# A change to a kernel

A Trainium2 kernel in raw Bass for eight cores. Each change is traced through the code before it is run; then its result is given, and at the end why.

## The inputs

From the reference program:

~~~python
kernel_name = 'mk_decoder_preln_d2_seqx_r8_732a14'
~~~

The reference program's inputs, by name, type and shape, before any split over the cores:

~~~text
x: float32 [8, 256, 128]
ctx_768: float32 [8, 512, 96]
L0_attn_Wqkv: float32 [128, 384]
L0_attn_Wproj: float32 [128, 128]
L0_attn_lambda_q1: float32 [64]
L0_attn_lambda_k1: float32 [64]
L0_attn_lambda_q2: float32 [64]
L0_attn_lambda_k2: float32 [64]
L0_xattn_Wq: float32 [128, 128]
L0_xattn_bq: float32 [128]
L0_xattn_Wk: float32 [96, 128]
L0_xattn_bk: float32 [128]
L0_xattn_Wv: float32 [96, 128]
L0_xattn_bv: float32 [128]
L0_xattn_Wo: float32 [128, 128]
L0_xattn_bo: float32 [128]
L0_ffn_w1: float32 [512, 128]
L0_ffn_b1: float32 [512]
L0_ffn_w2: float32 [128, 512]
L0_ffn_b2: float32 [128]
L1_attn_Wq: float32 [128, 128]
L1_attn_Wk: float32 [128, 128]
L1_attn_Wv: float32 [128, 128]
L1_attn_Wo: float32 [128, 128]
L1_xattn_Wq: float32 [128, 128]
L1_xattn_bq: float32 [128]
L1_xattn_Wk: float32 [96, 128]
L1_xattn_bk: float32 [128]
L1_xattn_Wv: float32 [96, 128]
L1_xattn_bv: float32 [128]
L1_xattn_W1: float32 [128, 256]
L1_xattn_b1: float32 [256]
L1_xattn_W2: float32 [256, 128]
L1_xattn_b2: float32 [128]
L1_ffn_w_gate: int32 [384, 128]
L1_ffn_w_up: int32 [384, 128]
L1_ffn_w_down: int32 [128, 384]
~~~

## The kernel

This version passes the check below. Parts that the changes do not touch are left out, as marked.

~~~python
import math
from contextlib import ExitStack
import numpy as np
import concourse.bass as bass
from concourse import mybir
F32 = mybir.dt.float32
BF16 = mybir.dt.bfloat16
I32 = mybir.dt.int32
ALU = mybir.AluOpType
ACT = mybir.ActivationFunctionType
AX = mybir.AxisListType
NCORES = 8
P = 128
B, S, D = 8, 256, 128
SC, DC = 512, 96
HD = 8
TILES = S // P
LN_EPS = 1e-5
EPS = 1e-6
SCALE = 1.0 / math.sqrt(HD)
LAMBDA_INIT = 0.8 - 0.6 * math.exp(-0.3 * 1)
MASKED = -1e30
NPART = 3
Q_PARTS = (0, 1, 2, 0, 1, 0)
K_PARTS = (0, 1, 0, 1, 0, 2)
Q_RUNS = ((0, 0, 3), (3, 0, 2), (5, 0, 1))
K_RUNS = ((0, 0, 2), (2, 0, 2), (4, 0, 1), (5, 2, 1))
STACK = len(Q_PARTS) * HD
ROWS = STACK + NPART
VW = 32
QH, KVH = 32, 8
# ... lines 32 to 38 left out
WARM = dict(a0=42, c0=8, a1=48, c1=28)
W_A0 = dict(qk=0, v=320, ident=384, proj=512, projp=640, end=768)
COL = dict(c0q=0, c0k=1, c1q=2, c1k=3, f1=4, m1=8)
ROW = dict(c0v=0, c0o=1, f1=2, c1v=3, m2=4)
class Config:
    pass
def attention_config(kind):
# ... lines 46 to 48 left out
    c.key_tiles = SC // P if kind == "cross" else S // P
# ... lines 50 to 108 left out
def build_program(nc):
# ... lines 110 to 112 left out
    ctx_all = dram_in("ctx_all", [B, DC, SC])
# ... lines 114 to 126 left out
    with ctx:
# ... lines 128 to 131 left out
        def sems(prefix, names):
            return {n: sem(f"{prefix}_{n}") for n in names.split()}
        def scratch(name, shape, dt):
            return nc.dram_tensor(name, shape, dt, kind="Internal").ap()
        ps = ctx.enter_context(nc.psum_tensor("ps", [P, 8, 512], F32))
# ... lines 137 to 149 left out
        pair = sb("pair", [P, 2, 2, 4, HD])
        mx = sb("mx", [P, 64])
        m_parts = sb("m_parts", [P, 2, NPART * 16], BF16)
# ... lines 153 to 159 left out
        sq = sb("sq", [P, TILES, D])
# ... lines 161 to 163 left out
        stage = sb("stage", [P, 2 * (B * S * D // P + (B - 1) * SC)], BF16)
        q_stage, k_stage = stage[0:STACK, 0:QH * S], stage[0:STACK, QH * S:(QH + KVH) * S]
        qs, ks_a0 = sb("qs", [P, QH * S], BF16), sb("ks_a0", [P, KVH * S], BF16)
        qc, ks_a1 = sb("qc", [P, 16 * S], BF16), qs[:, 16 * S:32 * S]
        ks_c = sb("ks_c", [P, 16 * SC], BF16)
        q_stack = dict(a0=qs, c0=qc, a1=qs[:, 0:16 * S], c1=qc)
        k_stack = dict(a0=ks_a0, c0=ks_c, a1=ks_a1, c1=ks_c)
        vaug = dict(a0=sb("v_a0", [P, 16, VW]), c0=sb("v_c", [P, 64, VW]), a1=sb("v_a1", [P, 32, VW]))
        vaug["c1"] = vaug["c0"]
        v_nat = sb("v_nat", [P, TILES, 64])
        parts = dict(a0=sb("parts_a0", [P, 3, NPART, S], BF16), ck=sb("parts_ck", [P, 2, NPART, SC], BF16),
                     qk=sb("parts_qk", [P, 2, NPART, S], BF16))
        rest = dict(a0=sb("rest_a0", [P, 3, S]), ck=sb("rest_ck", [P, 2, SC]), qk=sb("rest_qk", [P, 2, S]))
# ... lines 177 to 191 left out
        alpha = sb("alpha", [P, FH1 + D])
        ones = sb("ones", [P, P])
        ctxT = sb("ctxT", [DC, SC])
        NX = B * S * D // P
        chk = stage[:, :].bitcast(F32)
        diag = sq
        both = sb("both", [P, 3])
        bounds = sb("bounds", [P, 5])
        safe = sb("safe", [P, 1], I32)
        o_own, x_gen = (hid[:, i, :].rearrange("p (t d) -> p t d", d=D) for i in range(2))
# ... lines 202 to 210 stand in the diff
        NORM = "own mv sd xn tp xT"
# ... lines 212 to 220 stand in the diff
        KV = " q_in k_in v_in"
        ATT_MAX = " s_mm s_max m_split m_tp m_ev row0 row1 row2 row3"
        late_att = sems("late", ATT + ATT_MAX)
        att = dict(a0=sems("a0", ATT + KV + ATT_MAX + " order order_late o_add"), **{k: late_att | sems(k, KV) for k in ("c0", "a1", "c1")})
        TAIL = "o_tp o_ev mm mm_ev mm2 add"
        tail_a0 = sems("tail_a0", TAIL)
        late_tail = sems("tail", TAIL)
        tail = dict(a0=(tail_a0, 0), c0=(late_tail, 0), a1=(late_tail, 1), c1=(late_tail, 2))
        ffn = sems("ffn", "up act hid out add")
        ffn_base = dict(f1=(0, 0, 0), c1=(4, 4, 1), f2=(6, 6, 2))
        prep = sems("prep", "lam_sum lam_exp abs alpha alpha_ev f1 f2")
        hyp = sems("hyp", "v e")
        flag_of = sems("flag", "gram both mm safe")
        gen = sems("gen", "turn scan x ctx mm h low l k_st k_in verdict v")
        TURN = {what: i + 1 for i, what in enumerate(("scores", "seen", "clip", "exp", "p", "tp", "pT", "av", "o"))}
# ... lines 236 to 240 left out
        cfg = dict(a0=attention_config("causal"), c0=attention_config("cross"),
                   a1=attention_config("hyper"), c1=attention_config("cross"))
        cfg["a0"].before = dict.fromkeys(("steps", "groups", "fills", "units", "maxed"), 0)
        before = dict(cfg["a0"].before)
        for k in ("c0", "a1", "c1"):
# ... lines 246 to 253 left out
        def split_max(eng, op, A, c, u, count):
            n = c.unit_cols
            src, pt, left = mx[:, u * n:(u + 1) * n], m_parts[:, u % 2, 0:NPART * n].rearrange("p (a n) -> p a n", n=n), m_rest[:, u % 2, 0:n]
            op.tensor_copy(pt[:, 0, :], src).then_inc(A["m_split"], 1)
            eng.wait_ge(A["m_split"], 4 * count - 3)
            op.tensor_tensor(left, src, pt[:, 0, :], ALU.subtract).then_inc(A["m_split"], 1)
            eng.wait_ge(A["m_split"], 4 * count - 2)
            op.tensor_copy(pt[:, 1, :], left).then_inc(A["m_split"], 1)
            eng.wait_ge(A["m_split"], 4 * count - 1)
            op.tensor_tensor(pt[:, 2, :], left, pt[:, 1, :], ALU.subtract).then_inc(A["m_split"], 1)
        def reordered(u, v):
# ... lines 265 to 270 stand in the diff
            def keep_warm(b, count):
                for _ in range(count):
                    nc.tensor.matmul(bank(b), identb[:, :], mask_qk[:, :, :].rearrange("p a b -> p (a b)"), start=True, stop=True)
            def norm_pe(k, r=0):
                N, base = norm[k]
                n = base + r
                pe.wait_ge(N["xn"], TILES * (n + 1))
                for j in range(TILES):
                    last = nc.tensor.transpose(bank(7)[:, j * P:(j + 1) * P], xn[:, j, :], ident)
                last.then_inc(N["tp"], 1)
                pe.wait_ge(N["xT"], n + 1)
            def project_a0(r=0):
                J = split_a0
                for i in range(2):
                    nc.tensor.matmul(bank(i)[:, 0:S], wa0[:, i * P:(i + 1) * P], xT[:, :], start=True, stop=True)\
                        .then_inc(J["mm"], 1)
                nc.tensor.matmul(bank(2)[0:64, 0:S], wa0[:, 256:320], xT[:, :], start=True, stop=True).then_inc(J["mm"], 1)
# ... lines 288 to 290 left out
                last.then_inc(J["v_mm"], 1)
            def project_ctx(i, b):
                J = split_ck
                nc.tensor.matmul(bank(b), w_ctx[:, 2 * i * D:(2 * i + 1) * D], ctxT[:, :], start=True, stop=True)\
                    .then_inc(J["mm"], 1)
                for kt in range(SC // P):
                    last = nc.tensor.matmul(bank(b + 1)[:, kt * P:(kt + 1) * P], ctxT[:, kt * P:(kt + 1) * P],
                                            w_ctx[:, (2 * i + 1) * D:(2 * i + 2) * D], start=True, stop=True)
                last.then_inc(J["v_mm"], 1)
            def project_query(k, r=0):
                w = (w_c0 if k == "c0" else w_c1)[:, 0:D]
                J, _ = split_q[k]
                nc.tensor.matmul(bank(0)[:, 0:S], w, xT[:, :], start=True, stop=True).then_inc(J["mm"], 1)
            def score_fill(k, f, n=STACK):
                c = cfg[k]
                o, q, kk = bank(4 + f % 2), q_stack[k][0:n, :], k_stack[k][0:n, :]
                if c.kind == "cross":
                    h, qt = divmod(f, TILES)
                    return nc.tensor.matmul(o, q[:, h * S + qt * P:h * S + (qt + 1) * P], kk[:, h * SC:(h + 1) * SC],
# ... lines 310 to 324 left out
            def scores(k, t):
                c = cfg[k]
                slot, q, kk = ps[:, 2 * (t % 2):2 * (t % 2) + 2, :], q_stack[k][:, :], k_stack[k][:, :]
                if c.kind == "cross":
                    flat = slot.rearrange("p a n -> p (a n)")
                    for kt in range(c.key_tiles):
                        last = nc.tensor.matmul(flat[:, kt * S:(kt + 1) * S], kk[:, t * SC + kt * P:t * SC + (kt + 1) * P],
                                                q[:, t * S:(t + 1) * S], start=True, stop=True)
                    return last
                for j in range(2):
                    h, o = 2 * t + j, slot[:, j, :]
                    qh = q[:, h * S:(h + 1) * S]
                    if c.kind == "hyper":
# ... lines 338 to 340 left out
                        continue
# ... lines 342 to 362 left out
                        else:
                            block_, first = (h // 4) * 2 + kt, (j % 2) * 512
                            rhs = pr[:, first:first + S] if kt == 0 else pr[:, first + S:first + S + P]
                            o = o if kt == 0 else av[32 * j:32 * j + 32, P:S]
                        last = nc.tensor.matmul(o, vaug[k][:, block_, :], rhs, start=(kt == 0), stop=(kt == c.key_tiles - 1),
                                                skip_group_check=True)
                return last
            def attention_pe(k, r=0):
                c, A = cfg[k], att[k]
                f0, t0, g0, u0 = counts(k, r)
                row = [A[f"row{u}"] for u in range(4)] if c.has_max else []
# ... lines 374 to 381 stand in the diff
                        if k == "a0" and i in (6, 12, 18):
                            pe.wait_ge(A["order_late"], 3 * r + i // 6)
                        if i >= 2:
                            pe.wait_ge(A["s_max"], f0 + i - 1)
                        score_fill(k, i, P if r == 0 else STACK).then_inc(A["s_mm"], 1)
                        if i < c.unit_fills + c.lead:
                            keep_warm(6, 1 if k == "a0" else 2 if i >= c.unit_fills else 1)
                    elif what == "max_turn":
                        pe.wait_ge(A["m_split"], 4 * (u0 + i + 1))
                        if max_turned:
                            pe.wait_ge(A["m_ev"], max_turned)
# ... lines 393 to 396 left out
                        nc.tensor.matmul(bank(7)[0:NPART * n, S:S + P], m_parts[:, i % 2, 0:NPART * n], identb[:, :],
                                         start=True, stop=True, skip_group_check=True).then_inc(A["m_tp"], 1)
                    elif what == "step":
                        if c.has_max and i == 0:
                            keep_warm(6, c.warm)
                        if c.has_max and i % c.unit_steps == 0:
                            pe.wait_ge(row[i // c.unit_steps], 16 * (r + 1 + c.before["maxed"]))
# ... lines 404 to 430 left out
            def tail_pe(k, r=0):
                (T, base), A, c = tail[k], att[k], cfg[k]
                n = base + r
# ... lines 434 to 437 left out
                if k == "c1":
                    return
                wt = dict(a0=wa0[:, W_A0["proj"]:W_A0["proj"] + D], c0=w_c0[:, D:2 * D], a1=w_h[:, 3, :])[k]
# ... lines 441 to 443 left out
                last.then_inc(T["mm"], 1)
# ... lines 445 to 461 left out
            def mlp_pe(k, src, w1, w2, tiles):
                for ht in range(tiles):
                    nc.tensor.matmul(bank(ht)[:, 0:S], w1[:, ht * P:(ht + 1) * P], src, start=True, stop=True)\
# ... lines 465 to 473 left out
            def hyper_split_pe():
                J = split_a1
                for i in range(2):
                    nc.tensor.matmul(bank(4 + i)[:, 0:S], w_h[:, i, :], xT[:, :], start=True, stop=True).then_inc(J["mm"], 1)
# ... lines 478 to 480 left out
                last.then_inc(J["v_mm"], 1)
                for i in range(2):
                    pe.wait_ge(J["sq"], i + 1)
                    nc.tensor.matmul(bank(i)[:, 0:S], head_sum, sq_sb[:, i, :], start=True, stop=True).then_inc(J["sum"], 1)
            def alphas_pe():
                pe.wait_ge(prep["abs"], 1)
                pe.wait_ge(ini["ones"], 1)
# ... lines 488 to 492 left out
            def flag_pe():
# ... lines 494 to 497 left out
                sources += [chk[0:DC, NX + i * P:NX + (i + 1) * P] for i in range((B - 1) * SC // P)]
                sources += [ctxT[:, i * P:(i + 1) * P] for i in range(SC // P)]
                sources += [wa0[:, i * P:(i + 1) * P] for i in (0, 1, 2, W_A0["proj"] // P)]
                sources += [w_ctx[:, 0:D], w_c0[:, 0:D]]
                for i, x in enumerate(sources):
# ... lines 503 to 505 left out
            def flag_sums_pe():
                pe.wait_ge(flag_of["both"], 1)
                nc.tensor.matmul(bank(5)[:, 0:3], ones[:, :], both[:, :], start=True, stop=True).then_inc(flag_of["mm"], 1)
            def general_pe():
                c, A = cfg["c0"], att["c0"]
                pe.wait_ge(A["o_nrm"], c.groups)
                for f in range(c.fills):
# ... lines 513 to 521 left out
                    for kt in range(c.key_tiles):
                        last = nc.tensor.matmul(bank(1)[:, 0:HD], pT_gen[:, kt * P:(kt + 1) * P],
                                                vaug["c0"][:, kt * 16 + h, 0:HD], start=(kt == 0), stop=(kt == c.key_tiles - 1))
                    last.then_inc(gen["turn"], 1)
                pe.wait_ge(gen["turn"], turn(c.fills - 1, "o"))
                for kt in range(c.key_tiles):
                    last = nc.tensor.matmul(bank(2)[:, 0:D], ones[:, :], vaug["c0"][:, kt * 16:(kt + 1) * 16, 0:HD],
                                            start=(kt == 0), stop=(kt == c.key_tiles - 1))
                last.then_inc(gen["turn"], 1)
                for r in range(1, B):
                    norm_pe("a0", r)
                    project_a0(r)
                    attention_pe("a0", r)
                    tail_pe("a0", r)
                    norm_pe("c0", r)
# ... lines 537 to 543 stand in the diff
                            pe.wait_ge(gen["scan"], 2 * ((r - 1) * c.fills + f))
                        score_fill("c0", f).then_inc(gen["scan"], 1)
                pe.wait_ge(gen["verdict"], 1)
                nc.tensor.matmul(bank(7)[:, 0:1], ones[:, :], nan_sum[:, :], start=True, stop=True).then_inc(gen["verdict"], 1)
                pe.wait_ge(gen["verdict"], 3)
                pe.wait_ge(gen["ctx"], 16 * B)
            pe.wait_ge(ld["a0"], 16)
            norm_pe("a0")
            project_a0()
            pe.wait_ge(ld["second"], 16 * 5)
            project_ctx(0, 4)
            pe.wait_ge(ini["identb"], 1)
            pe.wait_ge(ini["masks"], 2)
            pe.wait_ge(split_a0["l"], 3)
            keep_warm(0, WARM["a0"])
            pe.wait_ge(split_ck["low"], 2)
            pe.wait_ge(att["c0"]["v_in"], 1)
            pe.wait_ge(ini["rows"], 2)
            pe.wait_ge(ini["zeros"], 2)
# ... lines 563 to 567 left out
            pe.wait_ge(ini["zeros"], 4)
# ... lines 569 to 582 left out
            norm_pe("a1")
            hyper_split_pe()
            pe.wait_ge(att["a1"]["v_in"], 1)
            project_ctx(1, 4)
            keep_warm(6, WARM["a1"])
            pe.wait_ge(split_ck["low"], 4)
            pe.wait_ge(att["c1"]["v_in"], 1)
            attention_pe("a1")
            tail_pe("a1")
            norm_pe("c1")
            project_query("c1")
            keep_warm(6, WARM["c1"])
            attention_pe("c1")
            tail_pe("c1")
            pe.wait_ge(late_tail["o_ev"], 3)
            mlp_pe("c1", oT[:, :], w_c1[:, D:D + FHX], w_c1[:, D + FHX:].rearrange("p (t d) -> p t d", d=D), FHX // P)
# ... lines 599 to 602 left out
        def _(act):
            def norm_act(k, r=0):
                N, base = norm[k]
                n = base + r
                act.wait_ge(N["mv"], TILES * (n + 1))
                nc.scalar.activation(sd[:, :], mv[:, :, 1], ACT.Sqrt, bias=eps_col[:, 0:1]).then_inc(N["sd"], 1)
            def xT_act(k, r=0):
                N, base = norm[k]
                n = base + r
                act.wait_ge(N["tp"], n + 1)
                o, i = xT[:, :], bank(7)[:, 0:S]
                if k == "a0":
                    o, i = o.rearrange("f (p j) -> f j p", j=TILES), i.rearrange("f (j p) -> f j p", j=TILES)
                nc.scalar.activation(o, i, ACT.Copy).then_inc(N["xT"], 1)
            def high_part(J, count, dst, src, bias):
                act.wait_ge(J["mm"], count)
                nc.scalar.activation(dst, src, ACT.Identity, bias=bias).then_inc(J["h"], 1)
# ... lines 620 to 634 stand in the diff
                        ins = nc.scalar.activation(*reordered(u, v), ACT.Copy)
                    ins.then_inc(A["order_late"], 1)
            def causal_values(r=0):
                act.wait_ge(split_a0["v_ev"], r + 1)
                act.dma_start(v_dram.rearrange("(j p) d -> p j d", p=P), v_nat[:, :, :]).then_inc(split_a0["v_st"], 16)
                reorder_late(r)
                act.wait_ge(split_a0["v_st"], 16 * (r + 1))
                for c in range(8):
                    act.dma_start(vaug["a0"][16 * c:16 * c + 16, :, 0:HD],
                                  v_dram.rearrange("(x t) (c d) -> c t x d", t=16, d=HD)[c]).then_inc(att["a0"]["v_in"], 16)
            def hyper_split_act():
                J = split_a1
                for i in range(2):
                    act.wait_ge(J["clip"], i + 1)
                    nc.scalar.activation(sq_sb[:, i, :], clip_sb[:, i, :], ACT.Square).then_inc(J["sq"], 1)
                for i in range(2):
                    act.wait_ge(J["sum"], i + 1)
                    nc.scalar.activation(x0_sb[:, i, :], bank(i)[:, 0:S], ACT.Sqrt, bias=eps_col[:, 1:2]).then_inc(J["x0"], 1)
# ... lines 653 to 658 stand in the diff
                for what, i in act_order(c):
                    if what == "exp":
                        act.wait_ge(A["sc"], t0 + i + 1)
                        if i % c.spg == 0 and i >= c.ring:
                            act.wait_ge(A["av"], g0 + i // c.spg - 1)
                        slot = ps[:, 2 * (i % 2):2 * (i % 2) + 2, :]
                        o = probs[:, i % c.ring, :].rearrange("p (a n) -> p a n", a=2)
                        n = S + P if c.kind == "causal" else 512
                        nc.scalar.activation(o[:, :, 0:n], slot[:, :, 0:n], ACT.Exp, scale=SCALE,
                                             bias=eps_col[:, 2:3] if c.kind == "hyper" else 0.0).then_inc(A["exp"], 1)
                    else:
# ... lines 670 to 674 left out
            def tail_act(k, r=0):
                T, base = tail[k]
                n = base + r
                act.wait_ge(T["o_tp"], n + 1)
                nc.scalar.activation(oT[:, :], bank(0)[:, 0:S], ACT.Copy).then_inc(T["o_ev"], 1)
                if k == "a0":
                    act.wait_ge(T["mm"], n + 1)
# ... lines 682 to 694 left out
            def hyper_in_act():
                for i, (fn, o, s, bias) in enumerate(((ACT.Sqrt, 1, 0, eps_col[:, 1:2]), (ACT.Sqrt, 4, 3, 0.0),
# ... lines 697 to 699 left out
            def hyper_out_act():
                for i, (fn, o, s, bias) in enumerate(((ACT.Sqrt, 2, 1, 0.0), (ACT.Exp, 4, 3, 0.0),
# ... lines 702 to 704 left out
            def general_act():
                for f in range(cfg["c0"].fills):
                    act.wait_ge(gen["turn"], turn(f, "clip"))
# ... lines 708 to 710 left out
                for r in range(1, B):
# ... lines 712 to 720 left out
                    high_part(gen, r, parts["ck"][:, 0, 0, :], bank(4), cols[:, COL["c0k"]:COL["c0k"] + 1])
            act.dma_start(wa0[:, :], in_a0).then_inc(ld["a0"], 16)
            act.wait_ge(ini["eps"], 3)
# ... lines 724 to 730 left out
            for x in (qs[64:P, :], ks_a0[64:P, :], ks_c[64:P, :], qc[64:P, :]):
                x = x.bitcast(F32)
                nc.scalar.activation(x, eps_col[64:P, 0:1].broadcast_to([64, x.shape[1]]), ACT.Copy, scale=0.0).then_inc(ini["zeros"], 1)
            act.wait_ge(ini["values"], 1)
# ... lines 735 to 752 left out
            norm_act("a1")
            hyper_in_act()
            xT_act("a1")
            hyper_split_act()
            split_ctx_act(1, "c1")
            attention_act("a1")
            tail_act("a1")
            hyper_out_act()
            norm_act("c1")
            xT_act("c1")
            split_query_act("c1")
            attention_act("c1")
            tail_act("c1")
            mlp_act("c1", FHX // P, ACT.Relu, COL["m1"])
# ... lines 767 to 770 left out
        def _(dve):
# ... lines 772 to 775 left out
            def norm_dve(k, r=0, x=x_res):
                N, base = norm[k]
                n = base + r
                for j in range(TILES):
                    nc.vector.bn_stats(bn[:, j, :], x[:, j, :]).then_inc(N["own"], 1)
                for j in range(TILES):
                    dve.wait_ge(N["own"], 3 * n + j + 1)
                    nc.vector.bn_aggr(mv[:, j, :], bn[:, j, :]).then_inc(N["mv"], 1)
                dve.wait_ge(N["sd"], n + 1)
                nc.vector.reciprocal(rs[:, :], sd[:, :]).then_inc(N["own"], 1)
                dve.wait_ge(N["own"], 3 * n + 3)
                for j in range(TILES):
                    ins = nc.vector.tensor_scalar(xn[:, j, :], x[:, j, :], mv[:, j, 0:1], rs[:, j:j + 1], ALU.subtract, ALU.mult)
                    if k == "a1":
# ... lines 790 to 792 left out
            def low_parts(J, count, pt, rs_, src, bias):
                dve.wait_ge(J["h"], count)
                if bias is None:
                    ins = nc.vector.tensor_tensor(rs_, src, pt[:, 0, :], ALU.subtract)
                else:
                    ins = nc.vector.scalar_tensor_tensor(rs_, src, bias, pt[:, 0, :], ALU.add, ALU.subtract)
                ins.then_inc(J["low"], 1)
                dve.wait_ge(J["low"], 2 * count - 1)
                nc.vector.tensor_copy(pt[:, 1, :], rs_).then_inc(J["low"], 1)
                dve.wait_ge(J["low"], 2 * count)
                nc.vector.tensor_tensor(pt[:, 2, :], rs_, pt[:, 1, :], ALU.subtract).then_inc(J["l"], 1)
            def split_a0_dve(r=0):
                for i, n in enumerate((P, P, 64)):
                    low_parts(split_a0, 3 * r + i + 1, parts["a0"][0:n, i, :, :], rest["a0"][0:n, i, :], bank(i)[0:n, 0:S], None)
            def split_query_dve(k, r=0):
                i = COL[k + "q"]
                J, base = split_q[k]
                low_parts(J, base + r + 1, parts["qk"][:, 0, :, :], rest["qk"][:, 0, :],
                          bank(0)[:, 0:S], cols[:, i:i + 1])
            def split_ctx_dve(i, k):
                J, col, row = split_ck, COL[k + "k"], ROW[k + "v"]
                low_parts(J, i + 1, parts["ck"][:, i, :, :], rest["ck"][:, i, :], bank(4), cols[:, col:col + 1])
                dve.wait_ge(J["v_mm"], i + 1)
                dve.wait_ge(ini["values"], 2)
                nc.vector.tensor_tensor(
                    vaug[k][:, :, 0:HD].rearrange("p (t h) d -> p t h d", h=16),
                    bank(5).rearrange("p (t h d) -> p t h d", h=16, d=HD),
                    rows[:, row:row + 1, :].rearrange("p o (h d) -> p o h d", d=HD).broadcast_to([P, SC // P, 16, HD]),
# ... lines 821 to 828 stand in the diff
                                      k_stage.rearrange("p (c x t) -> p x c t", c=8, t=16)).then_inc(A["order"], 1)
                for v in range(2):
                    nc.vector.tensor_copy(*reordered(0, v)).then_inc(A["order"], 1)
            def take_max(k, f):
                c = cfg[k]
                src = bank(4 + f % 2)
                if c.kind == "cross":
                    return nc.vector.tensor_reduce(mx[:, f:f + 1], src, AX.X, ALU.max, negate=True)
                g, s = divmod(f, 3)
                ov = mx[:, :].rearrange("p (h v) -> p v h", v=2)
                if s == 0:
                    return nc.vector.tensor_reduce(ov[:, 0, 4 * g:4 * g + 4], src.rearrange("p (h n) -> p h n", h=4),
                                                   AX.X, ALU.max, negate=True)
                h = 4 * g + 2 * (s - 1)
                return nc.vector.tensor_reduce(ov[:, 1, h:h + 2], src.rearrange("p (h n) -> p h n", h=2), AX.X, ALU.max,
                                               negate=True)
            def normalise(k, c, A, g, g0):
# ... lines 846 to 849 left out
                nc.vector.reciprocal(rd, prod[:, :, :, HD]).then_inc(A["o_rd"], 1)
                dve.wait_ge(A["o_rd"], n_rd * (g0 + g) + 1)
                if k == "a0":
# ... lines 853 to 855 left out
                    nc.vector.tensor_tensor(pr, prod[:, :, :, 0:HD], rd.unsqueeze(3).broadcast_to([P, 2, 4, HD]), ALU.mult)\
                        .then_inc(A["o_nrm"], 1)
                    dve.wait_ge(A["o_nrm"], g0 + g + 1)
                    o = o_all[:, :, 2 * HD * g:2 * HD * (g + 1)].rearrange("p v (i d) -> p v i d", d=HD)
                    prv = pr.rearrange("p v (i e) d -> p v e i d", e=2)
                    nc.vector.tensor_tensor(o, prv[:, :, 0], prv[:, :, 1], ALU.add).then_inc(A["o_add"], 1)
                    return
                o = o_all[:, :, 4 * HD * g:4 * HD * (g + 1)].rearrange("p v (j d) -> p v j d", d=HD)
                nc.vector.tensor_tensor(o, prod[:, :, :, 0:HD], rd.unsqueeze(3).broadcast_to([P, 2, 4, HD]), ALU.mult)\
                    .then_inc(A["o_nrm"], 1)
            def attention_dve(k, r=0):
                c, A = cfg[k], att[k]
                f0, _, g0, u0 = counts(k, r)
                for what, i in dve_order(c):
# ... lines 870 to 876 left out
                    elif what == "rows":
                        dve.wait_ge(A["m_tp"], u0 + i + 1)
                        n = c.unit_cols
                        nc.vector.tensor_copy(m_rows[0:NPART * n, i, :], bank(7)[0:NPART * n, S:S + P]).then_inc(A["m_ev"], 1)
                    else:
                        normalise(k, c, A, i, g0)
            def add_rows(row):
                link(nc.vector.tensor_tensor(x_res[:, :, :], x_res[:, :, :], rows[:, row:row + 1, :].broadcast_to([P, TILES, D]),
                                             ALU.add))
            def add_bank(x, src, done, count):
                nc.vector.tensor_tensor(x[:, :, :].rearrange("p t d -> p (t d)"), src,
                                        x[:, :, :].rearrange("p t d -> p (t d)"), ALU.add).then_inc(done, 1)
                dve.wait_ge(done, count)
            def tail_dve(k, r=0, x=x_res):
                T, base = tail[k]
                n = base + r
                dve.wait_ge(T["mm2"] if k == "a0" else T["mm"], n + 1)
                add_bank(x, bank(2 if k == "a0" else 1)[:, 0:S], T["add"], n + 1)
            def ffn_dve(k):
# ... lines 896 to 903 left out
                add_bank(x_res, bank(6)[:, 0:S], ffn["add"], n + 1)
# ... lines 905 to 908 left out
            def space_norms(v):
                link(nc.vector.tensor_tensor(sq[:, :, 1:D], v[:, :, 1:D], v[:, :, 1:D], ALU.mult))
                return nc.vector.tensor_reduce(tok[:, 0, :], sq[:, :, 1:D], AX.X, ALU.add)
            def log_map():
# ... lines 913 to 917 left out
                link(nc.vector.tensor_scalar(T_(3), T_(2), -1.0, None, ALU.add))
                nc.vector.scalar_tensor_tensor(T_(3), T_(2), 1.0, T_(3), ALU.add, ALU.mult).then_inc(hyp["v"], 1)
# ... lines 920 to 924 left out
                nc.vector.tensor_tensor(T_(5), T_(2), T_(4), ALU.add).then_inc(hyp["v"], 1)
                dve.wait_ge(hyp["e"], 4)
                link(nc.vector.tensor_scalar(T_(9), T_(9), EPS, None, ALU.add))
# ... lines 928 to 930 left out
                N, _ = norm["a1"]
                nc.vector.tensor_tensor(xn[:, :, 0], T_(7), T_(10), ALU.mult).then_inc(N["xn"], 1)
                nc.vector.tensor_tensor(sp, sp, per_token(T_(10)), ALU.mult).then_inc(N["xn"], TILES - 1)
            def hyper_split_dve():
                J = split_a1
                for i in range(2):
                    dve.wait_ge(J["mm"], i + 1)
                    nc.vector.tensor_scalar(clip_sb[:, i, :], bank(4 + i)[:, 0:S], -5.0, 5.0, ALU.max, ALU.min).then_inc(J["clip"], 1)
                dve.wait_ge(J["v_mm"], 1)
                dve.wait_ge(ini["values"], 3)
                nc.vector.tensor_copy(vaug["a1"][:, :, 0:HD], bank(6)[:, 0:S].rearrange("p (b d) -> p b d", d=HD))\
                    .then_inc(att["a1"]["v_in"], 1)
                for i in range(2):
                    dve.wait_ge(J["sq"], i + 1)
                    link(nc.vector.tensor_scalar(clip_sb[:, i, :], clip_sb[:, i, :], space_row, None, ALU.mult))
                for i, what in enumerate("qk"):
                    dve.wait_ge(J["x0"], i + 1)
                    nc.vector.scalar_tensor_tensor(f_sb[:, i, :], x0_sb[:, i, :], time_row[what], clip_sb[:, i, :],
                                                   ALU.mult, ALU.add).then_inc(J["f"], 1)
                for i in range(2):
                    dve.wait_ge(J["f"], i + 1)
                    low_parts(J, i + 1, parts["qk"][:, i, :, :], rest["qk"][:, i, :], f_sb[:, i, :], None)
            def exp_map():
                T, base = tail["a1"]
                dve.wait_ge(T["mm"], base + 1)
# ... lines 956 to 959 left out
                nc.vector.tensor_scalar(T_(1), T_(0), 0.0, EPS, ALU.max, ALU.add).then_inc(hyp["v"], 1)
# ... lines 961 to 965 left out
                link(nc.vector.tensor_scalar(T_(7), T_(6), 1.0 / 72, 1.0, ALU.mult, ALU.add))
                for div in (42, 20, 6):
                    link(nc.vector.tensor_tensor(T_(7), T_(7), T_(6), ALU.mult))
                    link(nc.vector.tensor_scalar(T_(7), T_(7), 1.0 / div, 1.0, ALU.mult, ALU.add))
# ... lines 970 to 977 left out
                link(nc.vector.tensor_tensor(T_(9), T_(9), T_(7), ALU.add))
                link(nc.vector.tensor_scalar(T_(10), T_(3), EPS, None, ALU.add))
# ... lines 980 to 984 left out
                link(nc.vector.tensor_tensor(x_res[:, :, 1:D], x_res[:, :, 1:D], sp, ALU.add))
                dve.wait_ge(hyp["e"], 7)
                link(nc.vector.tensor_tensor(x_res[:, :, 0], x_res[:, :, 0], T_(1), ALU.add))
            def causal_values_dve(r=0):
                dve.wait_ge(split_a0["v_mm"], r + 1)
                nc.vector.tensor_copy(v_nat[:, :, :].rearrange("p j d -> p (j d)"), bank(3)[:, 0:P]).then_inc(split_a0["v_ev"], 1)
            def flag_dve():
# ... lines 992 to 994 left out
                link(nc.vector.tensor_reduce(both[:, 0:2], diag[:, :, :], AX.X, ALU.add))
# ... lines 996 to 998 left out
                link(nc.vector.scalar_tensor_tensor(both[:, 1:2], bounds[:, 0:1], 11.0, both[:, 1:2], ALU.mult, ALU.add))
                for v in (bk, coef_):
                    link(nc.vector.scalar_tensor_tensor(bounds[:, 0:1], v, v, bounds[:, 0:1], ALU.mult, ALU.add))
                nc.vector.tensor_tensor(both[:, 0:1], both[:, 0:1], bounds[:, 0:1], ALU.add).then_inc(flag_of["both"], 1)
            def verdict_dve():
                dve.wait_ge(flag_of["mm"], 1)
# ... lines 1005 to 1010 left out
            def general_dve():
# ... lines 1012 to 1015 left out
                def find_nans(i, done, count):
                    dve.wait_ge(done, count)
                    nc.vector.tensor_scalar(s_gen, bank(4 + i % 2), SCALE, None, ALU.mult).then_inc(done, 1)
                    dve.wait_ge(done, count + 1)
# ... lines 1020 to 1022 left out
                for f in range(c.fills):
# ... lines 1024 to 1028 left out
                    step(nc.vector.tensor_reduce(total, p_gen, AX.X, ALU.add))
# ... lines 1030 to 1032 left out
                    nc.vector.tensor_copy(o_own[:, qt, HD * h:HD * (h + 1)], bank(1)[:, 0:HD]).then_inc(gen["turn"], 1)
                dve.wait_ge(gen["turn"], turn(c.fills - 1, "o") + 1)
                step(nc.vector.tensor_scalar(v_mean, bank(2)[:, 0:D], 1.0 / SC, None, ALU.mult))
                for r in range(1, B):
# ... lines 1037 to 1045 left out
                    low_parts(gen, r, parts["ck"][:, 0, :, :], rest["ck"][:, 0, :], bank(4), cols[:, COL["c0k"]:COL["c0k"] + 1])
                    for f in range(c.fills):
                        find_nans(r * c.fills + f, gen["scan"], 2 * ((r - 1) * c.fills + f) + 1)
                nc.vector.tensor_reduce(nan_sum[:, :], nan_cols[:, 0:B * c.fills], AX.X, ALU.add).then_inc(gen["verdict"], 1)
# ... lines 1050 to 1055 left out
            for i, value in enumerate((LN_EPS, 1.0 + EPS, L1_SHIFT)):
                nc.vector.memset(eps_col[:, i:i + 1], value).then_inc(ini["eps"], 1)
# ... lines 1058 to 1064 left out
            nc.vector.tensor_reduce(lam[:, 0:2], lam_v[:, 0], AX.X, ALU.add).then_inc(prep["lam_sum"], 1)
            nc.vector.memset(coef[:, :, :], 1.0 - LAMBDA_INIT)
            dve.wait_ge(ld["const"], 16)
            nc.vector.tensor_copy(mask_kq[:, :], consts[:, 0:P]).then_inc(ini["masks"], 1)
            nc.vector.tensor_copy(mask_qk[:, :, :], consts[:, P:2 * P].unsqueeze(1).broadcast_to([P, 4, P])).then_inc(ini["masks"], 1)
            split_ctx_dve(0, "c0")
            link(nc.vector.tensor_reduce(both[:, 2:3], parts["ck"][:, 0, 0, :], AX.X, ALU.max, apply_absolute_value=True))
# ... lines 1072 to 1074 left out
            link(nc.vector.tensor_scalar(lam[:, 0:1], lam[:, 0:1], LAMBDA_INIT, -(1.0 - LAMBDA_INIT), ALU.add, ALU.mult))
# ... lines 1076 to 1094 left out
            norm_dve("a1")
# ... lines 1096 to 1098 left out
            split_ctx_dve(1, "c1")
            attention_dve("a1")
            exp_map()
            norm_dve("c1")
            split_query_dve("c1")
            attention_dve("c1")
            add_rows(ROW["m2"])
            ffn_dve("c1")
# ... lines 1107 to 1109 left out
        def _(pool):
# ... lines 1111 to 1114 left out
            def signal(ins, done):
                chained[done] = chained.get(done, 0) + 1
                ins.then_inc(ini[done], 1)
                pool.wait_ge(ini[done], chained[done])
            def blank_values(k):
                link(nc.gpsimd.memset(vaug[k][:, :, :], 0.0))
                signal(nc.gpsimd.memset(vaug[k][:, :, HD:HD + 1], 1.0), "values")
            def key_ones(k):
                signal(nc.gpsimd.memset(k_stack[k][32:64, :].bitcast(F32), ONES_BF16), "keys")
            def store_keys(i, k):
                pool.wait_ge(split_ck["l"], i + 1)
                pool.dma_start(parts_k[k].rearrange("s r t -> r s t"), parts["ck"][:, i, :, :]).then_inc(split_ck[f"st{i}"], 16)
                if i:
                    pool.wait_ge(late_tail["add"], i)
                pool.wait_ge(ini["keys"], 2)
                pool.wait_ge(split_ck[f"st{i}"], 16)
                v = parts_k[k].rearrange("s (d h) t -> (s d) h t", d=HD)
                for place, part, count in K_RUNS:
                    pool.dma_start(k_stack[k][HD * place:HD * (place + count), :].rearrange("p (h t) -> p h t", t=SC),
                                   v[HD * part:HD * (part + count)]).then_inc(att[k]["k_in"], 16)
            def split_maxima(k):
                c, A = cfg[k], att[k]
# ... lines 1137 to 1152 left out
            store_keys(0, "c0")
            blank_values("a1")
# ... lines 1155 to 1158 left out
            link(nc.gpsimd.tensor_tensor(t0, t1, t0, ALU.subtract))
            nc.gpsimd.tensor_tensor(t1, f1w[:, :], t0, ALU.mult).then_inc(prep["abs"], 1)
            pool.wait_ge(prep["alpha_ev"], 2)
            link(nc.gpsimd.tensor_tensor(t1[:, 0:FH1], t0[:, 0:FH1], alpha[:, 0:FH1], ALU.mult))
            link(nc.gpsimd.tensor_tensor(t1[:, FH1:2 * FH1].rearrange("p (t d) -> p t d", d=D),
                                         t0[:, FH1:2 * FH1].rearrange("p (t d) -> p t d", d=D),
                                         alpha[:, FH1:FH1 + D].unsqueeze(1).broadcast_to([P, FH1 // P, D]), ALU.mult))
            link(nc.gpsimd.tensor_tensor(t1, t1, f1w[:, :], ALU.subtract))
            nc.gpsimd.tensor_tensor(f1w[:, :], f1w[:, :], t1, ALU.add).then_inc(prep["f1"], 1)
            pool.wait_ge(prep["f1"], 1)
            split_maxima("c0")
# ... lines 1170 to 1182 stand in the diff
                                 v[HD * part:HD * (part + count)]).then_inc(done, 16)
            def stack_a0(r=0):
# ... lines 1185 to 1210 stand in the diff
                    sp.wait_ge(A["m_ev"], counts(k, r)[3] + u + 1)
                    w = c.unit_heads * S
                    sp.dma_start(q_stack[k][STACK:ROWS, u * w:(u + 1) * w], m_rows[0:NPART * c.unit_cols, u, :])\
                        .then_inc(A[f"row{u}"], 16)
            def general_sp():
                sp.wait_ge(split_ck["v_mm"], 1)
                for r in range(1, B):
                    if r >= 2:
                        sp.wait_ge(norm_of["c0"]["xn"], TILES * r)
                        sp.wait_ge(gen["l"], r - 1)
                    sp.dma_start(x_gen, x_all[r].rearrange("(p j) d -> p j d", j=TILES)).then_inc(gen["x"], 16)
                    sp.dma_start(ctxT[:, :], ctx_all[r]).then_inc(gen["ctx"], 16)
                    stack_a0(r)
                    max_rows("a0", r)
                    stack_query("c0", r)
# ... lines 1226 to 1232 stand in the diff
            for dst, src in ((ctxT[:, :], ctx_all[0]), (w_ctx[:, :], in_ctx), (cols[:, :], in_cols),
                             (rows[:, :, :].rearrange("p a d -> p (a d)"), in_rows),
                             (lam_in[:, :, :].rearrange("p a n -> p (a n)"), in_lam)):
                sp.dma_start(dst, src).then_inc(ld["second"], 16)
            stack_a0()
            for dst, src, done in ((w_c0[:, :], in_c0, "weights"), (f1w[:, :], in_f1, "weights"),
                                   (w_h[:, :, :].rearrange("p m d -> p (m d)"), in_h, "weights"), (w_c1[:, :], in_c1, "weights"),
                                   (f2i, in_f2, "weights")):
                sp.dma_start(dst, src).then_inc(ld[done], 16)
            max_rows("a0")
            sp.wait_ge(att["a0"]["order"], 3)
            sp.wait_ge(att["a0"]["order_late"], 3)
            sp.dma_start(chk[:, 0:NX].rearrange("p (b n) -> p b n", b=B), x_all.rearrange("b (p j) d -> p b (j d)", j=TILES))\
                .then_inc(ld["check"], 16)
            sp.dma_start(chk[0:DC, NX:].rearrange("p (b n) -> p b n", n=SC), ctx_all[1:B].rearrange("b c t -> c b t"))\
# ... lines 1248 to 1255 left out
            stack_query("c1")
            max_rows("c1")
            sp.wait_ge(ffn["add"], 3)
# ... lines 1259 to 1268 left out
def lay_out(a):
    def by_d(w):
        return w.reshape(w.shape[0], -1, HD).transpose(0, 2, 1).reshape(w.shape[0], -1)
# ... lines 1272 to 1308 left out
~~~

## The check

Each version is built for the chip and then run in the instruction-level simulator with its race detector on. The run must end, and the outputs must be finite and agree with the reference within bounds. A version can fail by a data race, a semaphore race, a deadlock, NaN or inf, wrong values, a read of memory that it has not written, or a refusal by the build. The simulator fills memory that was never written with NaN and refuses most reads of bytes that still belong to an earlier tile. The race detector takes semaphore waits and drains, with what follows from them, as order. Queue order serves between TensorE's matmuls and transposes, except in the row-tile case below; on another engine it does not order a compute instruction's write after an earlier compute instruction's read, whatever the distance. It also counts as data races, when nothing orders them, two engines on one PSUM bank and 32-partition quadrant, reads included; two matmuls from different row tiles of one tiling mode into one bank and quadrant; and two Pool instructions in which different Q7 cores both read or both write the same 16 partitions, the cores being counted from each operand's start partition. A wait on an engine's compute instruction covers its earlier compute instructions. Most reads of SBUF or PSUM bytes last written under another tensor's name are refused, padding included.

## Change 1, to the kernel above

~~~diff
--- before.py
+++ after.py
@@ -202,9 +202,7 @@
         v_mean, nan_cols = hid[:, 2, 0:D], gate_sb[:, 0, :]
         s_gen, p_gen, pT_gen = probs[:, 4, 0:SC], probs[:, 4, SC:2 * SC], probs[:, 5, 0:SC]
         nan_sum, nan_mask = sb("nan_sum", [P, 1]), sb("nan_mask", [P, 1], I32)
-        parts_q = {k: scratch(f"parts_q_{k}", (NPART, 256 if k == "a0" else P, S), BF16) for k in ("a0", "c0", "a1", "c1")}
-        parts_k = {k: scratch(f"parts_k_{k}", (NPART, 64 if k == "a0" else P, SC if k[0] == "c" else S), BF16)
-                   for k in ("a0", "c0", "a1", "c1")}
+        parts_k = {k: scratch(f"parts_k_{k}", (NPART, P, SC), BF16) for k in ("c0", "c1")}
         v_dram = scratch("v_dram", (S, 64), F32)
         ld = sems("ld", "x a0 const second weights check")
         ini = sems("ini", "eps ones identb masks values keys rows zeros fresh")
@@ -212,9 +210,9 @@
         norm_of = dict(a0=sems("norm_a0", NORM), c0=sems("norm_c0", NORM))
         late_norm = sems("norm", NORM)
         norm = {k: (norm_of[k], 0) for k in norm_of} | {k: (late_norm, i) for i, k in enumerate(("f1", "a1", "c1", "f2"))}
-        split_a0 = sems("split_a0", "mm h low l st v_mm v_ev v_st")
-        split_c0 = sems("split_c0", "mm h low l st")
-        split_a1 = sems("split_a1", "mm clip sq sum x0 f h low l st v_mm")
+        split_a0 = sems("split_a0", "mm h low l v_mm v_ev v_st")
+        split_c0 = sems("split_c0", "mm h low l")
+        split_a1 = sems("split_a1", "mm clip sq sum x0 f h low l v_mm")
         split_q = dict(c0=(split_c0, 0), c1=(split_a1, 2))
         split_ck = sems("split_ck", "mm h low l st0 st1 v_mm")
         ATT = "sc exp av av_ev o_tp o_rd o_nrm"
@@ -265,6 +263,19 @@
             qo = qs[0:STACK, :].rearrange("p (h v c t) -> p v h c t", v=2, c=32, t=4)
             qi = q_stage.rearrange("p (c h v t) -> p v h c t", h=QH, v=2, t=4)
             return qo[:, v, 8 * u:8 * u + 8], qi[:, v, 8 * u:8 * u + 8]
+        def stack_part(queue, dst, i, which, part, done):
+            for slot, own in enumerate(which):
+                if own == part:
+                    queue.dma_start(dst[HD * slot:HD * (slot + 1), :], parts["qk"][:, i, part, :]).then_inc(done, 16)
+        def stage_a0(queue, i, part, A):
+            for slot, own in enumerate(K_PARTS if i == 2 else Q_PARTS):
+                if own != part:
+                    continue
+                if i == 2:
+                    queue.dma_start(k_stage[HD * slot:HD * (slot + 1), :], parts["a0"][0:64, i, part, :]).then_inc(A["k_in"], 16)
+                else:
+                    row = HD * slot + HD // 2 * i
+                    queue.dma_start(q_stage[row:row + HD // 2, :], parts["a0"][:, i, part, :]).then_inc(A["q_in"], 16)
         block = ctx.enter_context(nc.Block())
         @block.tensor
         def _(pe):
@@ -374,8 +385,8 @@
                 if k == "a0":
                     pe.wait_ge(A["order"], 3 * (r + 1))
                 else:
-                    pe.wait_ge(A["q_in"], 16 * len(Q_RUNS) * (r + 1))
-                    pe.wait_ge(A["k_in"], 16 * len(K_RUNS) * (r + 1))
+                    pe.wait_ge(A["q_in"], 16 * len(Q_PARTS) * (r + 1))
+                    pe.wait_ge(A["k_in"], 16 * (len(K_PARTS) if k == "a1" else len(K_RUNS)) * (r + 1))
                 turned, max_turned = g0, u0
                 for what, i, *more in pe_order(c):
                     if what == "fill":
@@ -537,7 +548,7 @@
                     project_query("c0", r)
                     pe.wait_ge(gen["ctx"], 16 * r)
                     nc.tensor.matmul(bank(4), w_ctx[:, 0:D], ctxT[:, :], start=True, stop=True).then_inc(gen["mm"], 1)
-                    pe.wait_ge(A["q_in"], 16 * len(Q_RUNS) * (r + 1))
+                    pe.wait_ge(A["q_in"], 16 * len(Q_PARTS) * (r + 1))
                     pe.wait_ge(gen["k_in"], 16 * len(K_RUNS) * r)
                     for f in range(c.fills):
                         if r > 1 or f:
@@ -620,15 +631,22 @@
             def split_a0_act(r=0):
                 for i, n in enumerate((P, P, 64)):
                     high_part(split_a0, 3 * r + i + 1, parts["a0"][0:n, i, 0, :], bank(i)[0:n, 0:S], 0.0)
+                for i in range(3):
+                    act.wait_ge(split_a0["h"], 3 * r + i + 1)
+                    stage_a0(act, i, 0, att["a0"])
             def split_query_act(k, r=0):
                 i = COL[k + "q"]
                 J, base = split_q[k]
                 high_part(J, base + r + 1, parts["qk"][:, 0, 0, :], bank(0)[:, 0:S], cols[:, i:i + 1])
+                act.wait_ge(J["h"], base + r + 1)
+                if k == "c1":
+                    act.wait_ge(ini["fresh"], 2)
+                stack_part(act, q_stack[k], 0, Q_PARTS, 0, att[k]["q_in"])
             def split_ctx_act(i, k):
                 high_part(split_ck, i + 1, parts["ck"][:, i, 0, :], bank(4), cols[:, COL[k + "k"]:COL[k + "k"] + 1])
             def reorder_late(r):
                 A = att["a0"]
-                act.wait_ge(A["q_in"], 16 * len(Q_RUNS) * (r + 1))
+                act.wait_ge(A["q_in"], 16 * 2 * len(Q_PARTS) * (r + 1))
                 act.wait_ge(ini["rows"], 1)
                 for u in range(1, 4):
                     for v in range(2):
@@ -653,6 +671,10 @@
                 for i in range(2):
                     act.wait_ge(J["f"], i + 1)
                     nc.scalar.activation(parts["qk"][:, i, 0, :], f_sb[:, i, :], ACT.Copy).then_inc(J["h"], 1)
+                act.wait_ge(ini["fresh"], 1)
+                for i, (dst, which, done) in enumerate(((q_stack["a1"], Q_PARTS, "q_in"), (ks_a1, K_PARTS, "k_in"))):
+                    act.wait_ge(J["h"], i + 1)
+                    stack_part(act, dst, i, which, 0, att["a1"][done])
             def attention_act(k, r=0):
                 c, A = cfg[k], att[k]
                 _, t0, g0, _ = counts(k, r)
@@ -821,8 +843,8 @@
                     ALU.add).then_inc(att[k]["v_in"], 1)
             def reorder(r=0):
                 A = att["a0"]
-                dve.wait_ge(A["q_in"], 16 * len(Q_RUNS) * (r + 1))
-                dve.wait_ge(A["k_in"], 16 * len(K_RUNS) * (r + 1))
+                dve.wait_ge(A["q_in"], 16 * 2 * len(Q_PARTS) * (r + 1))
+                dve.wait_ge(A["k_in"], 16 * len(K_PARTS) * (r + 1))
                 dve.wait_ge(ini["keys"], 1)
                 dve.wait_ge(ini["rows"], 1)
                 nc.vector.tensor_copy(ks_a0[0:STACK, :].rearrange("p (x c t) -> p x c t", c=8, t=16),
@@ -1170,13 +1192,14 @@
             nc.gpsimd.tensor_scalar(f2w[:, :, :].rearrange("p a n -> p (a n)"), f2i, WSCALE, None, ALU.mult)\
                 .then_inc(prep["f2"], 1)
             pool.wait_ge(prep["f2"], 1)
-            store_keys(1, "c1")
+            pool.wait_ge(late_tail["add"], 1)
             signal(nc.gpsimd.memset(ks_a1[32:64, :].bitcast(F32), 0.0), "fresh")
             signal(nc.gpsimd.memset(qc[32:64, :].bitcast(F32), 0.0), "fresh")
+            store_keys(1, "c1")
             split_maxima("c1")
         @block.sync
         def _(sp):
-            def runs(k, dst, src, done, which, t):
+            def runs(dst, src, done, which, t):
                 v = src.rearrange("s (d h) t -> (s d) h t", d=HD)
                 for place, part, count in which:
                     sp.dma_start(dst[HD * place:HD * (place + count), :].rearrange("p (h t) -> p h t", t=t),
@@ -1185,26 +1208,19 @@
                 J, A = split_a0, att["a0"]
                 for i in range(3):
                     sp.wait_ge(J["l"], 3 * r + i + 1)
-                    n, dst = (64, parts_k["a0"]) if i == 2 else (P, parts_q["a0"][:, i * P:(i + 1) * P, :])
-                    sp.dma_start(dst.rearrange("s r t -> r s t"), parts["a0"][0:n, i, :, :]).then_inc(J["st"], 16)
-                sp.wait_ge(J["st"], 16 * 3 * (r + 1))
-                runs("a0", q_stage, parts_q["a0"], A["q_in"], Q_RUNS, S)
-                runs("a0", k_stage, parts_k["a0"], A["k_in"], K_RUNS, S)
+                    for part in (1, 2):
+                        stage_a0(sp, i, part, A)
             def stack_query(k, r=0):
                 J, base = split_q[k]
                 sp.wait_ge(J["l"], base + r + 1)
-                sp.dma_start(parts_q[k].rearrange("s r t -> r s t"), parts["qk"][:, 0, :, :]).then_inc(J["st"], 16)
-                sp.wait_ge(J["st"], 16 * (base + r + 1))
-                runs(k, q_stack[k], parts_q[k], att[k]["q_in"], Q_RUNS, S)
+                for part in (1, 2):
+                    stack_part(sp, q_stack[k], 0, Q_PARTS, part, att[k]["q_in"])
             def stack_a1():
                 J, A = split_a1, att["a1"]
-                for i, dst in enumerate((parts_q["a1"], parts_k["a1"])):
+                for i, (dst, which, done) in enumerate(((q_stack["a1"], Q_PARTS, "q_in"), (ks_a1, K_PARTS, "k_in"))):
                     sp.wait_ge(J["l"], i + 1)
-                    sp.dma_start(dst.rearrange("s r t -> r s t"), parts["qk"][:, i, :, :]).then_inc(J["st"], 16)
-                sp.wait_ge(J["st"], 32)
-                sp.wait_ge(ini["fresh"], 2)
-                runs("a1", q_stack["a1"], parts_q["a1"], A["q_in"], Q_RUNS, S)
-                runs("a1", ks_a1, parts_k["a1"], A["k_in"], K_RUNS, S)
+                    for part in (1, 2):
+                        stack_part(sp, dst, i, which, part, A[done])
             def max_rows(k, r=0):
                 c, A = cfg[k], att[k]
                 for u in range(c.units):
@@ -1226,7 +1242,7 @@
                     sp.wait_ge(gen["l"], r)
                     sp.dma_start(parts_k["c0"].rearrange("s r t -> r s t"), parts["ck"][:, 0, :, :]).then_inc(gen["k_st"], 16)
                     sp.wait_ge(gen["k_st"], 16 * r)
-                    runs("c0", ks_c, parts_k["c0"], gen["k_in"], K_RUNS, SC)
+                    runs(ks_c, parts_k["c0"], gen["k_in"], K_RUNS, SC)
                 sp.dma_start(ctxT[:, :], ctx_all[0]).then_inc(gen["ctx"], 16)
             sp.dma_start(x_res[:, :, :], x_all[0].rearrange("(p j) d -> p j d", j=TILES)).then_inc(ld["x"], 16)
             sp.dma_start(consts[:, :], in_const).then_inc(ld["const"], 16)
~~~

### Trace

1. Diff order.
 - Scratch: `parts_q` goes; `parts_k` stays for c0 and c1 only.
 - Semaphores: `st` leaves `split_a0`, `split_c0` and `split_a1`; `st0`/`st1` stay.
 - New helpers `stack_part` and `stage_a0`: direct SBUF to SBUF DMAs, one per slot.
 - PE waits: `q_in` and `k_in` counts, in `attention_pe` and `general_pe`.
 - Act: part 0 of a0, of c0/c1 queries and of a1 is now sent from the Act queue; new waits on `ini["fresh"]`; `reorder_late` count.
 - DVE: `reorder` counts.
 - Pool: `fresh` memsets move ahead of `store_keys(1, "c1")`, behind `late_tail["add"]` 1.
 - SP: parts 1 and 2 only; the `st` waits and `sp.wait_ge(ini["fresh"], 2)` leave; `runs` loses an argument.

2. Are the shapes equal in volume and order? For c0, the source `parts["qk"][:, i, part, :]` is [128, 256] = 32768 elements; the destination is 8 rows of 16*256 = 4096, also 32768. The old view split rows as `(d h)` with d = 8, so row-major order agrees. For a0 queries, 128 rows go to 4 rows of 32*256 = 8192 at `HD * slot + HD // 2 * i`: i = 0 gives d 0..3, i = 1 gives d 4..7, as the old 256-row `(d h)` with h = 32. Keys: 64*256 = 16384 = 8*2048. The unchanged `max_rows` DMA already pairs 3 rows with 3n rows of 128, so such a reshape builds.

3. Do the slots match the runs? Q part 0 has slots 0, 3, 5; part 1 has 1, 4; part 2 has 2. `Q_RUNS` lays (0,1,2),(0,1),(0), the same. K part 0 has 0, 2, 4; part 1 has 1, 3; part 2 has 5. `K_RUNS` gives 0,1,0,1,0,2. Values land as before.

4. Counts. a0 queries: 2 values of i times 6 slots = 12 DMAs, 192 per round; `reorder` and `reorder_late` wait 16*2*6 = 192. a0 keys: 6 DMAs, 96, waited as 96. c0, a1, c1 queries: 3 from Act and 3 from SP, 96, waited as 96. a1 keys: 96, chosen by `k == "a1"`. c0 and c1 keys still come in 4 runs, 64. All reach exactly.

5. Does the new Act DMA read part 0 before it is written? `act.wait_ge(split_a0["h"], 3 * r + i + 1)` follows the writers' increments, and `act.wait_ge(J["h"], base + r + 1)` does so for queries. Parts 1 and 2 sit behind `l`; part 1 is written by the `low` copy earlier on DVE than the `l` instruction, and a wait on an engine's compute instruction covers its earlier compute instructions.

6. Can round r+1 overwrite `parts["a0"]` part 0 or `q_stage` too early? `high_part` waits on `mm`, which PE issues after the previous attention, and that waits on `order`, which DVE raises after `q_in` is full. The Act reads of `q_stage` raise `order_late`, which PE waits on at fills 6, 12 and 18. The reuse is ordered. The same chain keeps the next round's increments behind both waits on `q_in`, so no semaphore race appears there.

7. Can the Act waits deadlock? In `hyper_split_act` Act waits on `fresh` 1. Pool reaches it after `prep["f2"]` and `late_tail["add"]` 1, the c0 tail, which precedes a1. Formerly `fresh` followed `store_keys(1)`, which needs `split_ck["l"]` 2 and so `split_ctx_act(1, "c1")`, a later Act call; the Pool move removes that cycle. No deadlock results.

8. Is the memset itself safe against earlier users of `qs`? a0's PE reads precede the c0 tail's `mm`, on which the `add` depends. The place of the general path against the c0 tail is in left-out lines and is not guessed at.

9. With `sp.wait_ge(ini["fresh"], 2)` gone, what orders SP's writes to `ks_a1` after the memset? The memset is `ks_a1[32:64, :]`. SP runs `for part in (1, 2): stack_part(sp, dst, i, which, part, A[done])` with `K_PARTS` at i = 1. Part 1 goes to rows 8:16 and 24:32, outside the memset. Part 2 goes to slot 5, rows 40:48, inside it. The only printed wait before that DMA is `sp.wait_ge(J["l"], i + 1)`, so `l` ≥ 2.

10. Does `l` carry `fresh`? `l` comes from DVE's `low_parts`, which waits on `J["h"]`. In `hyper_split_act` both `h` increments come in the loop `for i in range(2): act.wait_ge(J["f"], i + 1)`, and only afterwards stands `act.wait_ge(ini["fresh"], 1)`. So h = 2 can be reached with fresh = 0; DVE then gives l = 2 and SP issues the DMA. Act's wait orders only Act's own later instructions, its part 0 copies. The common ancestor is `late_tail["add"]` 1, which leaves Pool's memset and the DVE-to-SP chain side by side.

11. Is there another path from Pool to SP? The Pool instructions after `fresh` are `store_keys(1)` and `split_maxima("c1")`, whose products serve c1. The earlier `f2` step is ahead of the memset and says nothing about its completion. `split_ctx_act(1)`, which does follow the `fresh` wait, feeds `split_ctx_dve(1, "c1")`, which stands after a1's low parts. No printed line closes the gap. The Trainium skill's architecture page says engines run in parallel and synchronise only through semaphores, so a memset that would usually be early is still unordered. Were it late, it would also zero the sixth key block.

12. c1 queries: Act raises `h` in `high_part` and waits on `fresh` 2 afterwards. SP's `stack_query("c1")` waits only on `l`, and Q part 1 slot 4 is rows 32:40 of `qc`, inside `qc[32:64, :]`. The printed lines give SP no wait on that memset either: a second instance of the same gap.

13. c0 queries need the `rows` fill of `qc`: PE waits `ini["rows"]` 2 well before the c0 projection whose `mm` Act needs, so that one is covered whichever queue writes.

14. Forecast: counts, layouts and reuse hold. The a1 key part 2 DMA into `ks_a1` rows 40:48 and the Pool memset of rows 32:64 write the same bytes with no order, and the detector judges by order and not by timing. This comes before the c1 instance in `qc`. A data race is expected; the residual doubt is a wait hidden in left-out lines.

Verdict before the run: it fails with a data race (chance of passing: 10 in 100).

### Result

The version failed with a data race.

~~~text
RaceCondition: Single-core race (core 0)
WRITE(qs) without proper synchronization with prior op WRITE(qs) which is Pool instruction #48, but this WRITE is only synchronized with Pool instructions through #46. The current op is SDMA packets on HWDGE queue of SP (qSPDynamicHW) engines 0,1,2,3,4,5,6,7 (#39 on engine 0).
Prior Instruction I-11139 :  PL Memset wait:S[tail_add]>=1 out=[dt.float32@qs_set+133120:[[4096, 32], [1, 2048]]] mode=Const constant=0  update:S[ini_fresh]++1
Current Instruction I-11508 :  SP DMACopy out=[dt.bfloat16@qs_set+331776:[[8192, 8], [256, 16], [1, 256]]] in=[dt.bfloat16@parts_qk_set+1280:[[1536, 128], [1, 1], [1, 256]]] queue=qSPDynamicHW mode=Copy oob_is_err=True cce_op=AluOpType.bypass single_packet=False ant_dge_precooked=False  update:S[a1_k_in]+=16
~~~

## Trying a fix

Steps 9 to 11 found this: SP's DMACopy I-11508, adding 16 to `a1_k_in`, writes `qs` beside Pool Memset I-11139 (`ini_fresh`), #48, with Pool covered only through #46. Step 12's `qc` gap is mended too: SP needs `fresh` 1 for a1 and `fresh` 2 for c1.

~~~diff
--- before.py
+++ after.py
@@ -1213,4 +1213,6 @@
             def stack_query(k, r=0):
                 J, base = split_q[k]
+                if k == "c1":
+                    sp.wait_ge(ini["fresh"], 2)
                 sp.wait_ge(J["l"], base + r + 1)
                 for part in (1, 2):
@@ -1218,4 +1220,5 @@
             def stack_a1():
                 J, A = split_a1, att["a1"]
+                sp.wait_ge(ini["fresh"], 1)
                 for i, (dst, which, done) in enumerate(((q_stack["a1"], Q_PARTS, "q_in"), (ks_a1, K_PARTS, "k_in"))):
                     sp.wait_ge(J["l"], i + 1)
~~~

Both memsets now complete before SP's copies into the same rows are issued. Pool reaches them after `prep["f2"]` and the c0 `add`, neither of which needs SP's a1 copies, so no wait cycle appears. Pool waits for `fresh` 1 before the instruction that raises 2, so the lower wait is not racy. The direct copies keep their counts. The residual risk is a hidden second race, chiefly in left-out lines or the general path. Chance of passing: 88 in 100.

The patched version passed the check.

The pass confirms that the patch removes the reported race and adds no deadlock on the simulated path; of its two waits, the one in `stack_a1` stands ahead of the reported DMA; the patched version was not run on a chip. The patch cures the fault and keeps the direct copies. It orders more than the reported pair needs: a1's query copies and key part 1 write outside the cleared bytes but now wait too. The wait could stand at `i == 1`, part 2. No run tested the c1 hunk alone.

## Why change 1 failed

The rule, from the check: two writes of the same bytes, one by Pool and one by an SP DMA, need a path of waits or drains between them. Before the change, `sp.wait_ge(ini["fresh"], 2)` in `stack_a1` gave that path ahead of the a1 stack copies. A chip is exposed too: the Trainium skill's architecture page calls unsynchronised concurrent access a real hazard, and a late memset would zero that key part.

The trace in hindsight. The forecast was right, and steps 9 and 10 decided it. The out offset 331776 is 8192*40 + 4096, which is row 40 at the first column of `ks_a1`; the source offset 1280 is 768 + 512, which is i = 1, part 2.

The recounts of 192, 96 and 64, the slot lists and the element volumes hold.

Step 13 rests on left-out lines: that `rows` stands for a fill of `qc` is likely, not shown. Step 8 leaves its general-path doubt open for the same reason.

Step 12's second gap, slot 4 of `qc`, is what the printed lines show, but lines 1248 to 1255, just ahead of `stack_query("c1")`, are left out, and the message shows only the first pair. The patched version closes it with its own wait for `fresh` 2 in `stack_query`. The pass also settles, for the path that the simulator ran, the counts and the Act deadlock that step 7 ruled out.

To carry over. When DMAs are split over two queues and a wait on a buffer's clearing memset moves with them, check that each queue writing cleared rows has its own path to that memset. A semaphore raised before the other engine's wait carries nothing of it.
